# Rebalancing routed-expert weighting between GpSimd and VectorE, with a reordered start-up on TensorE and VectorE

A Trainium2 kernel in raw Bass, reviewed for correctness before it was run.

## The reference

~~~python
import numpy as np
import jax
import jax.numpy as jnp
def _softmax(x, axis=-1):
    return jax.nn.softmax(x, axis=axis)
def _gelu(x):
    return jax.nn.gelu(x, approximate=True)
def _silu(x):
    return jax.nn.silu(x)
def _sigmoid(x):
    return jax.nn.sigmoid(x)
def _layernorm(x, axis=-1, eps=1e-05):
    m = jnp.mean(x, axis=axis, keepdims=True)
    v = jnp.var(x, axis=axis, keepdims=True)
    return (x - m) / jnp.sqrt(v + eps)
def _scatter_add(tgt, idx, src, axis=0):
    return tgt.at[idx].add(src)
def _segment_sum(src, seg, n):
    return jax.ops.segment_sum(src, seg, n)
kernel_name = 'mk_macaron_d1_jaxref_r8_ceed17'
def setup_inputs(seed: int=0):
    np.random.seed(seed)
    _w = jnp.asarray
    def _L0_attn_setup():
        import jax, jax.numpy as jnp
        import numpy as np
        D_MODEL = 128
        N_HEADS = 32
        HEAD_DIM = D_MODEL // N_HEADS
        EPS = 1e-05
        key = jax.random.key(seed)
        ks = jax.random.split(key, 6)
        B, S = (2, 256)
        scale = 1.0 / np.sqrt(D_MODEL)
        return {'x': jax.random.normal(ks[0], (B, S, D_MODEL), dtype=jnp.float32), 'Wqkv_w': jax.random.normal(ks[1], (3 * D_MODEL, D_MODEL), dtype=jnp.float32) * scale, 'Wqkv_b': jax.random.normal(ks[2], (3 * D_MODEL,), dtype=jnp.float32) * 0.01, 'gn_w': jnp.ones((D_MODEL,), dtype=jnp.float32), 'gn_b': jnp.zeros((D_MODEL,), dtype=jnp.float32), 'out_w': jax.random.normal(ks[3], (D_MODEL, D_MODEL), dtype=jnp.float32) * scale, 'out_b': jax.random.normal(ks[4], (D_MODEL,), dtype=jnp.float32) * 0.01}
    _L0_attn_in = _L0_attn_setup()
    def _L0_ffn_setup():
        import jax, jax.numpy as jnp
        import numpy as np
        B, S, D = (1, 256, 128)
        E, F = (16, 128)
        NG, TKG, K = (4, 2, 4)
        NSH = 2
        SCALE = 2.5
        STD = 0.02
        EPG = E // NG
        def _route(x_flat, router_w, bias):
            logits = x_flat.astype(jnp.float32) @ router_w.T
            scores = jax.nn.sigmoid(logits)
            s = scores + bias[None, :]
            sg = s.reshape(-1, NG, EPG)
            group_score = jax.lax.top_k(sg, 2)[0].sum(-1)
            gidx = jax.lax.top_k(group_score, TKG)[1]
            gmask = jnp.sum(jax.nn.one_hot(gidx, NG, dtype=jnp.float32), axis=1) > 0
            emask = jnp.repeat(gmask, EPG, axis=1)
            masked = jnp.where(emask, s, -1.0)
            topk_idx = jax.lax.top_k(masked, K)[1]
            tw = jnp.take_along_axis(scores, topk_idx, axis=1)
            tw = tw / (tw.sum(-1, keepdims=True) + 1e-20)
            tw = tw * SCALE
            return (topk_idx, tw)
        key = jax.random.key(seed)
        ks = jax.random.split(key, 8)
        return {'hidden_states': jax.random.normal(ks[0], (B, S, D), jnp.float32), 'router_w': jax.random.normal(ks[1], (E, D), jnp.float32) * STD, 'bias': jnp.zeros((E,), jnp.float32), 'gate_w': jax.random.normal(ks[2], (E, D, F), jnp.float32) * STD, 'up_w': jax.random.normal(ks[3], (E, D, F), jnp.float32) * STD, 'down_w': jax.random.normal(ks[4], (E, F, D), jnp.float32) * STD, 'sh_gate_w': jax.random.normal(ks[5], (D, NSH * F), jnp.float32) * STD, 'sh_up_w': jax.random.normal(ks[6], (D, NSH * F), jnp.float32) * STD, 'sh_down_w': jax.random.normal(ks[7], (NSH * F, D), jnp.float32) * STD}
    _L0_ffn_in = _L0_ffn_setup()
    _d = {'L0_attn_x': _L0_attn_in['x'], 'L0_attn_Wqkv_w': _L0_attn_in['Wqkv_w'], 'L0_attn_Wqkv_b': _L0_attn_in['Wqkv_b'], 'L0_attn_gn_w': _L0_attn_in['gn_w'], 'L0_attn_gn_b': _L0_attn_in['gn_b'], 'L0_attn_out_w': _L0_attn_in['out_w'], 'L0_attn_out_b': _L0_attn_in['out_b'], 'L0_ffn_router_w': _L0_ffn_in['router_w'], 'L0_ffn_bias': _L0_ffn_in['bias'], 'L0_ffn_gate_w': _L0_ffn_in['gate_w'], 'L0_ffn_up_w': _L0_ffn_in['up_w'], 'L0_ffn_down_w': _L0_ffn_in['down_w'], 'L0_ffn_sh_gate_w': _L0_ffn_in['sh_gate_w'], 'L0_ffn_sh_up_w': _L0_ffn_in['sh_up_w'], 'L0_ffn_sh_down_w': _L0_ffn_in['sh_down_w']}
    _x0 = _d['L0_attn_x']
    _d['L0_attn_x'] = jax.random.normal(jax.random.fold_in(jax.random.key(seed), 1), (4, 1024, 128), dtype=_x0.dtype)
    del _x0
    return _d
def reference(L0_attn_x, L0_attn_Wqkv_w, L0_attn_Wqkv_b, L0_attn_gn_w, L0_attn_gn_b, L0_attn_out_w, L0_attn_out_b, L0_ffn_router_w, L0_ffn_bias, L0_ffn_gate_w, L0_ffn_up_w, L0_ffn_down_w, L0_ffn_sh_gate_w, L0_ffn_sh_up_w, L0_ffn_sh_down_w):
    def _L0_attn_ref(x, Wqkv_w, Wqkv_b, gn_w, gn_b, out_w, out_b):
        import jax, jax.numpy as jnp
        import numpy as np
        D_MODEL = 128
        N_HEADS = 32
        HEAD_DIM = D_MODEL // N_HEADS
        EPS = 1e-05
        B, S, Dm = x.shape
        H, Dh = (N_HEADS, HEAD_DIM)
        qkv = x @ Wqkv_w.T + Wqkv_b
        qkv = qkv.reshape(B, S, 3, H, Dh)
        q, k, v = (qkv[:, :, 0], qkv[:, :, 1], qkv[:, :, 2])
        a = jnp.einsum('bthd,bshd->bhts', q, k)
        ctx = jnp.einsum('bhts,bshd->bthd', a, v)
        g = ctx.transpose(0, 2, 3, 1)
        mean = g.mean(axis=(2, 3), keepdims=True)
        var = ((g - mean) ** 2).mean(axis=(2, 3), keepdims=True)
        gh = (g - mean) * jax.lax.rsqrt(var + EPS)
        gh = gh * gn_w.reshape(H, Dh, 1) + gn_b.reshape(H, Dh, 1)
        ctx = gh.transpose(0, 3, 1, 2).reshape(B, S, Dm)
        return ctx @ out_w.T + out_b
    def _L0_ffn_ref(hidden_states, router_w, bias, gate_w, up_w, down_w, sh_gate_w, sh_up_w, sh_down_w):
        import jax, jax.numpy as jnp
        import numpy as np
        B, S, D = (1, 256, 128)
        E, F = (16, 128)
        NG, TKG, K = (4, 2, 4)
        NSH = 2
        SCALE = 2.5
        STD = 0.02
        EPG = E // NG
        def _route(x_flat, router_w, bias):
            logits = x_flat.astype(jnp.float32) @ router_w.T
            scores = jax.nn.sigmoid(logits)
            s = scores + bias[None, :]
            sg = s.reshape(-1, NG, EPG)
            group_score = jax.lax.top_k(sg, 2)[0].sum(-1)
            gidx = jax.lax.top_k(group_score, TKG)[1]
            gmask = jnp.sum(jax.nn.one_hot(gidx, NG, dtype=jnp.float32), axis=1) > 0
            emask = jnp.repeat(gmask, EPG, axis=1)
            masked = jnp.where(emask, s, -1.0)
            topk_idx = jax.lax.top_k(masked, K)[1]
            tw = jnp.take_along_axis(scores, topk_idx, axis=1)
            tw = tw / (tw.sum(-1, keepdims=True) + 1e-20)
            tw = tw * SCALE
            return (topk_idx, tw)
        x = hidden_states.reshape(-1, D)
        topk_idx, tw = _route(x, router_w, bias)
        combine = (jax.nn.one_hot(topk_idx, E, dtype=tw.dtype) * tw[..., None]).sum(1)
        h = jnp.einsum('td,edf->etf', x, gate_w)
        u = jnp.einsum('td,edf->etf', x, up_w)
        y = jnp.einsum('etf,efd->etd', jax.nn.silu(h) * u, down_w)
        routed = jnp.einsum('etd,te->td', y, combine)
        sh = jax.nn.silu(x @ sh_gate_w) * (x @ sh_up_w) @ sh_down_w
        return (routed + sh).reshape(hidden_states.shape)
    x = L0_attn_x
    x = x + 0.5 * _L0_ffn_ref(_layernorm(x, axis=-1), L0_ffn_router_w, L0_ffn_bias, L0_ffn_gate_w, L0_ffn_up_w, L0_ffn_down_w, L0_ffn_sh_gate_w, L0_ffn_sh_up_w, L0_ffn_sh_down_w)
    x = x + _L0_attn_ref(_layernorm(x, axis=-1), L0_attn_Wqkv_w, L0_attn_Wqkv_b, L0_attn_gn_w, L0_attn_gn_b, L0_attn_out_w, L0_attn_out_b)
    x = x + 0.5 * _L0_ffn_ref(_layernorm(x, axis=-1), L0_ffn_router_w, L0_ffn_bias, L0_ffn_gate_w, L0_ffn_up_w, L0_ffn_down_w, L0_ffn_sh_gate_w, L0_ffn_sh_up_w, L0_ffn_sh_down_w)
    return x
_drawn_inputs = setup_inputs
def setup_inputs(seed=0):
    import zlib
    import numpy as np
    out = dict(_drawn_inputs(seed))
    spreads = {'L0_attn_gn_w': (1.0, 0.2), 'L0_attn_gn_b': (0.0, 0.1), 'L0_ffn_bias': (0.0, 0.8)}
    factors = {'L0_attn_Wqkv_b': 8.0,
     'L0_attn_out_b': 7.93,
     'L0_ffn_router_w': 8.0,
     'L0_ffn_gate_w': 8.0,
     'L0_ffn_up_w': 8.0,
     'L0_ffn_down_w': 8.0,
     'L0_ffn_sh_gate_w': 8.0,
     'L0_ffn_sh_up_w': 8.0,
     'L0_ffn_sh_down_w': 8.0}
    for name, (base, spread) in spreads.items():
        noise = np.random.default_rng([zlib.crc32(name.encode()), seed]).standard_normal(out[name].shape)
        drawn = base * np.exp(spread * noise) if base else spread * noise
        out[name] = jnp.asarray(drawn.astype(out[name].dtype))
    for name, factor in factors.items():
        out[name] = (out[name] * factor).astype(out[name].dtype)
    return out
~~~

## The kernel before

This version passed the check below.

Parts that the change does not touch are left out, as marked.

~~~python
from contextlib import ExitStack
import concourse.bass as bass
from concourse import mybir
F32 = mybir.dt.float32
F32R = mybir.dt.float32r
U32 = mybir.dt.uint32
ALU = mybir.AluOpType
ACT = mybir.ActivationFunctionType
AX = mybir.AxisListType
P = 128
HEAD = 4
EPS = 1e-5
GROUPS, PER_GROUP = 4, 4
TOP_GROUPS, TOP_K = 2, 4
ROUTED_SCALE = 2.5
SHARED = 2
BLOCK = 512
TILES = BLOCK // P
NEAR_ZERO = 2.0 ** -24
def macaron_kernel(nc, x, Wqkv_w, Wqkv_b, gn_w, gn_b, out_w, out_b, router_w, bias,
                   gate_w, up_w, down_w, sh_gate_w, sh_up_w, sh_down_w, out):
    BATCH, SEQ, D = x.shape
    E = router_w.shape[0]
    UNITS = SHARED + E
    PAIR = 2 * UNITS
    BT = SEQ // P
    NBLK = BATCH * SEQ // BLOCK
    STEPS = 2 * NBLK
    PAIRS = STEPS // 2
    LAST = PAIRS - 1
    ATT0, ATT1 = 2, BATCH + 2
    LAG = 4
    SUS = 3
    SLOTS = 4
    POOL_WEIGHTED = (10, 13, 16)
    ESEM = 4
    CSEM = 2
    AHEAD = 10
    ROUTE_OPS = 27
    IDENT_AT = 4
    CONSTS = 12
    ATT_OPS = 20
    assert D == P and BT * P == SEQ and NBLK == 2 * BATCH and E == GROUPS * PER_GROUP
    x_v = x.rearrange("b (p j) d -> b p j d", j=BT)
    out_v = out.rearrange("b (p h j) d -> b h p j d", h=2, j=TILES)
    ctx = ExitStack()
    with ctx:
        def sb(name, shape, dt=F32):
            return ctx.enter_context(nc.sbuf_tensor(name, shape, dt))
        def pb(name):
            return ctx.enter_context(nc.psum_tensor(name, [P, 512], F32))
        def sem(name):
            return ctx.enter_context(nc.semaphore(name))
        X = sb("X", [P, BATCH * BT, P])
        W_in = sb("W_in", [P, UNITS, 3, P])
        W_hi = sb("W_hi", [P, UNITS, 3, P], F32R)
        W_lo = sb("W_lo", [P, UNITS, 3, P], F32R)
        XT = sb("XT", [P, BLOCK])
        XT_hi = sb("XT_hi", [P, 2, BLOCK], F32R)
        XT_lo = sb("XT_lo", [P, 2, BLOCK], F32R)
        S = sb("S", [P, 2, BLOCK])
        SU = sb("SU", [P, SUS, BLOCK])
        A = sb("A", [P, SLOTS, BLOCK])
        A_hi = sb("A_hi", [P, SLOTS, BLOCK], F32R)
        A_lo = sb("A_lo", [P, SLOTS, BLOCK], F32R)
        CB = sb("CB", [P, E, BLOCK])
        YT = sb("YT", [P, BLOCK])
        bst = sb("bst", [P, TILES, 6])
        parts = sb("parts", [P, 5, TILES])
        nmean = sb("nmean", [P, TILES])
        vareps = sb("vareps", [P, TILES])
        rstd = sb("rstd", [P, TILES])
        shift = sb("shift", [P, TILES])
        XN = sb("XN", [P, TILES, P])
        lg = sb("lg", [P, TILES, E])
        near = sb("near", [P, TILES, E])
        sil = sb("sil", [P, TILES, E])
        rcl = sb("rcl", [P, TILES, E])
        score = sb("score", [P, TILES, E])
        sel = sb("sel", [P, TILES, E])
        hi2 = sb("hi2", [P, TILES * GROUPS, 2])
        lo2 = sb("lo2", [P, TILES * GROUPS, 2])
        top1 = sb("top1", [P, TILES * GROUPS])
        mid = sb("mid", [P, TILES * GROUPS])
# ... lines 85 to 100 left out
        CT = sb("CT", [E * TILES, P])
        ones = sb("ones", [P, P])
        ident = sb("ident", [P, P])
        warm = sb("warm", [P, 1])
        half = sb("half", [P, BT])
# ... lines 106 to 110 left out
        RT = sb("RT", [P, E])
# ... lines 112 to 130 left out
        XA = sb("XA", [P, BT, P + 1])
        XAT = sb("XAT", [P, BT, P])
        GS = sb("GS", [P, P + 1])
# ... lines 134 to 141 left out
        AT = sb("AT", [P, P + 1])
# ... lines 143 to 159 left out
        gateP = [pb("gateP0"), pb("gateP1")]
        upP = [pb("upP0"), pb("upP1")]
        yP = pb("yP")
        prepP = pb("prepP")
        backP = pb("backP")
        attP = pb("attP")
        combT = nc.dram_tensor("combT", [STEPS, E, BLOCK], F32, kind="Internal").ap()
# ... lines 167 to 171 left out
        setup_psum, setup_sb = sem("setup_psum"), sem("setup_sb")
        gate_done, up_done, down_done = sem("gate_done"), sem("up_done"), sem("down_done")
        silu_done, mul_done = sem("silu_done"), sem("mul_done")
        weighted, pool_weighted = sem("weighted"), sem("pool_weighted")
        high_done, low_done = sem("high_done"), sem("low_done")
        y_copied, y_back, x_updated = sem("y_copied"), sem("y_back"), sem("x_updated")
        stats_seq, rstd_ready, xn_ready = sem("stats_seq"), sem("rstd_ready"), sem("xn_ready")
# ... lines 179 to 193 left out
        VE = E - len(POOL_WEIGHTED)
        POOLED = len(POOL_WEIGHTED)
        def weighted_by(step, w):
            if w in POOL_WEIGHTED:
                return pool_weighted, POOLED * step + POOL_WEIGHTED.index(w) + 1
            return weighted, VE * step + sum(v not in POOL_WEIGHTED for v in range(SHARED, w + 1))
        @block.sync
        def _(sp):
# ... lines 202 to 205 left out
            for i, w in enumerate((sh_gate_w, sh_up_w)):
                sp.dma_start(W_in[:, 0:SHARED, i, :],
                             w.rearrange("d (s f) -> d s f", s=SHARED)).then_inc(w_in[0], 16)
            sp.dma_start(W_in[:, 0:SHARED, 2, :],
                         sh_down_w.rearrange("(s f) d -> f s d", s=SHARED)).then_inc(w_in[0], 16)
            for g in range(E // ESEM):
                for i, w in enumerate((gate_w, up_w, down_w)):
# ... lines 213 to 219 left out
            for dst, src in ((Wq[:, 0:P], Wqkv_w[0:P]),
# ... lines 221 to 228 left out
                             (bob[:, :], out_b.unsqueeze(0).broadcast_to([P, P]))):
                sp.dma_start(dst, src).then_inc(small_in, 16)
            def spread_weights(t, first):
                sp.wait_ge(ct_ready, t + 1)
# ... lines 233 to 235 left out
                for g in range(E // CSEM):
                    if not first:
                        sp.wait_ge(high_done, UNITS * (t - 1) + SHARED + (g + 1) * CSEM)
                    src = combT[bass.ds(t, 1), g * CSEM:(g + 1) * CSEM, :]
                    sp.dma_start(CB[:, g * CSEM:(g + 1) * CSEM, :],
# ... lines 241 to 256 left out
        def _(pool):
# ... lines 258 to 262 left out
            def split_activations(n, slot):
                pool.wait_ge(high_done, n + 1)
                pool.tensor_tensor(A_lo[:, slot, :], A[:, slot, :], A_hi[:, slot, :].bitcast(F32),
                                   ALU.subtract).then_inc(low_done, 1)
            def step_rstd(t):
                pool.wait_ge(stats_seq, 4 * (t + 1))
# ... lines 269 to 272 left out
            def next_low(t, q):
                pool.wait_ge(xt_hi_ready, t + 1)
                pool.tensor_tensor(XT_lo[:, q, :], XT[:, :], XT_hi[:, q, :].bitcast(F32),
                                   ALU.subtract).then_inc(xt_lo_ready, 1)
            pool.memset(ident[:, :], 0.0).then_inc(const_seq, 1)
            pool.memset(half[:, :], -0.5).then_inc(const_seq, 1)
            pool.memset(ones[:, :], 1.0).then_inc(const_seq, 1)
# ... lines 280 to 287 left out
            pool.iota(enum[:, :, :, :], pattern=[[0, TILES], [1, E], [0, TOP_K]], base=0,
                      channel_multiplier=0, allow_small_or_imprecise_dtypes=True).then_inc(const_seq, 1)
            pool.wait_ge(const_seq, 9)
            pool.affine_select(out=before[:, :, :, :], in_=before[:, :, :, :], compare_op=ALU.is_ge,
# ... lines 292 to 301 left out
            def pair(p, first, attention, last):
                n = PAIR * p
                for u in range(PAIR):
                    w, s = u % UNITS, u // UNITS
                    if w in POOL_WEIGHTED:
                        pool.wait_ge(mul_done, n + u + 1)
                        pool.wait_ge(low_done, n + u + 1 - SLOTS)
                        pool.wait_ge(cb_in[(w - SHARED) // CSEM], 16 * (2 * p + s + 1))
                        pool.tensor_tensor(A[:, u % SLOTS, :], SU[:, u % SUS, :], CB[:, w - SHARED, :],
                                           ALU.mult).then_inc(pool_weighted, 1)
                    if w == 1 and not (last and s == 1):
                        step_rstd(2 * p + s + 1)
                    if w == 7 and not (last and s == 1):
                        next_low(2 * p + s + 1, (s + 1) % 2)
                    if attention and u == 5:
# ... lines 317 to 322 left out
                    if attention and u == 30:
                        pool.wait_ge(att_seq, ATT_OPS * (p - ATT0) + 15)
                        pool.tensor_tensor(grstd[:, :], gvar[:, :], half[:, 0:1],
                                           ALU.pow).then_inc(att_pow, 1)
                    if not (first and u == 0):
                        split_activations(n + u - 1, (u - 1) % SLOTS)
            for unit in range(AHEAD):
                split_low(unit)
            pair(0, True, False, False)
            for p in range(1, ATT0):
                pair(p, False, False, False)
            with pool.Fori(ATT0, ATT1) as p:
                pair(p, False, True, False)
            for p in range(ATT1, LAST):
                pair(p, False, False, False)
            pair(LAST, False, False, True)
            split_activations(PAIR * PAIRS - 1, (PAIR - 1) % SLOTS)
        @block.tensor
        def _(pe):
            def product(dst, hi_w, lo_w, hi_x, lo_x, start, stop):
                pe.matmul(dst, hi_w, hi_x, start=start, stop=False)
                pe.matmul(dst, lo_w, hi_x, start=False, stop=False)
                return pe.matmul(dst, hi_w, lo_x, start=False, stop=stop)
            def down(n, u, t):
                w = u % UNITS
                if w == 0 and not (isinstance(t, int) and t == 0):
                    pe.wait_ge(y_copied, t)
                pe.wait_ge(low_done, n + u + 1)
                product(yP[:, :], W_hi[:, w, 2, :], W_lo[:, w, 2, :], A_hi[:, u % SLOTS, :],
                        A_lo[:, u % SLOTS, :], w == 0, w == UNITS - 1).then_inc(down_done, 1)
            def transpose_back(t):
                pe.wait_ge(y_copied, t + 1)
                for j in range(TILES):
                    mm = pe.transpose(backP[:, j * P:(j + 1) * P], YT[:, j * P:(j + 1) * P], ident[:, :])
                mm.then_inc(y_back, 1)
            def transpose_next(t):
                pe.wait_ge(xn_ready, 2 * (t + 1))
                for j in range(TILES):
                    mm = pe.transpose(prepP[:, j * P:(j + 1) * P], XN[:, j, :], ident[:, :])
                mm.then_inc(xt_done, 1)
            def logits(t):
                pe.wait_ge(xt_ready, t + 1)
                for j in range(TILES):
                    mm = pe.matmul(prepP[:, j * E:(j + 1) * E], XT[:, j * P:(j + 1) * P], RT[:, :],
                                   start=True, stop=True)
                mm.then_inc(logits_done, 1)
            def transpose_weights(t):
                pe.wait_ge(route_seq, ROUTE_OPS * (t + 1))
                pe.transpose(prepP[:, 0:P], comb[:, :], ident[:, :]).then_inc(ct_done, 1)
            def attention_stage(u, b):
                v = ATT_OPS * b
# ... lines 374 to 379 left out
                if u in (12, 15):
                    g = (u - 12) // 3
                    if g == 0:
                        pe.wait_ge(x_updated, 2 * (b + ATT0))
                    else:
                        pe.wait_ge(att_act, 6 * b + 2)
                    for j in range(TILES):
                        mm = pe.transpose(backP[:, j * P:(j + 1) * P], XA[:, g * TILES + j, 0:P], ident[:, :])
                    mm.then_inc(att_pe, 1)
                if u == 16:
                    pe.wait_ge(att_act, 6 * b + 1)
                    pe.wait_ge(att_seq, v + 5)
                    pe.matmul(attP[:, 0:P], GS[:, 0:P], WvT[:, :], start=True, stop=True)
                    pe.matmul(attP[:, P:2 * P], s_row[:, :], WvT[:, :], start=True, stop=True)
                    pe.matmul(attP[:, 2 * P:3 * P], s_row[:, :], ident[:, :],
                              start=True, stop=True).then_inc(att_pe, 1)
                if u == 19:
                    pe.wait_ge(att_seq, v + 8)
                    pe.matmul(attP[:, 0:P], WkT[:, :], P1[:, :], start=True, stop=True).then_inc(att_pe, 1)
                if u == 21:
                    pe.wait_ge(att_seq, v + 10)
                    pe.matmul(attP[:, 0:P + 1], Mm[:, :], Wq[:, :], start=True, stop=True)
                    pe.matmul(attP[:, 2 * P:3 * P], Wq[:, 0:P], Mm[:, :],
                              start=True, stop=True).then_inc(att_pe, 1)
                if u == 23:
                    pe.wait_ge(att_act, 6 * b + 5)
                    pe.matmul(attP[:, 0:P + 1], Am[:, :], Gc[:, :], start=True, stop=True).then_inc(att_pe, 1)
                if u == 26:
                    pe.wait_ge(att_seq, v + 12)
                    pe.matmul(attP[:, 2 * P:2 * P + 1], blkm[:, :], chmean[:, :],
                              start=True, stop=True).then_inc(att_pe, 1)
                if u == 29:
                    pe.wait_ge(att_seq, v + 14)
                    pe.matmul(attP[:, 3 * P:3 * P + 1], blkm[:, :], dev2[:, :],
                              start=True, stop=True).then_inc(att_pe, 1)
                if u == 32:
                    pe.wait_ge(att_seq, v + 19)
                    pe.matmul(attP[:, 0:P], ATs[:, :], WoT[:, :], start=True, stop=True)
                    pe.matmul(attP[:, P:2 * P], zb[:, :], WoT[:, :], start=True, stop=True).then_inc(att_pe, 1)
                if u == 34:
                    pe.wait_ge(att_act, 6 * b + 6)
                    pe.wait_ge(att_seq, v + 20)
                    pe.wait_ge(x_updated, 2 * (b + ATT0) + 1)
                    for g, bank in enumerate((attP, backP)):
                        for j in range(TILES):
                            mm = pe.matmul(bank[:, j * P:(j + 1) * P], XAT[:, g * TILES + j, :], Bm[:, :],
                                           start=True, stop=True)
                        mm.then_inc(att_pe, 1)
            def pair(p, first, attention, last, after=False):
                n, t0 = PAIR * p, 2 * p
                for u in range(PAIR + (LAG if last else 0)):
                    w, s = u % UNITS, u // UNITS
                    if u < PAIR:
                        if first and u < UNITS:
                            if u < AHEAD:
                                pe.wait_ge(w_lo_done, u + 1)
                            else:
                                pe.wait_ge(w_lo_late, u + 1 - AHEAD)
                        if w == 0:
                            pe.wait_ge(xt_lo_ready, t0 + s + 1)
                        for i, (dst, done, left) in enumerate(((gateP[u % 2], gate_done, silu_done),
                                                               (upP[u % 2], up_done, mul_done))):
                            if not (first and u < 2):
                                pe.wait_ge(left, n + u - 1)
                            product(dst[:, :], W_hi[:, w, i, :], W_lo[:, w, i, :], XT_hi[:, s, :],
                                    XT_lo[:, s, :], True, True).then_inc(done, 1)
                    if not (first and u < LAG):
                        down(n, u - LAG, t0 + (u - LAG) // UNITS)
                    if w == 6 and not (first and s == 0):
                        if attention and s == 1:
                            pe.wait_ge(att_act, 6 * (p - ATT0) + 3)
                        if s == 0 and after:
                            pe.wait_ge(attended, 2 * (p - ATT0 + 1))
                        transpose_back(t0 + s - 1)
                    if first and u == 1:
                        transpose_weights(0)
                    if first and u == 6:
                        pe.wait_ge(small_in, 16 * 10)
                        for i, matrix in enumerate((Wk_in, Wv_in, Wo_in)):
                            mm = pe.transpose(attP[:, i * P:(i + 1) * P], matrix[:, :], ident[:, :])
                        mm.then_inc(setup_psum, 1)
                    if not (last and s >= 1):
                        if w == 5:
                            transpose_next(t0 + s + 1)
                        if w == 7:
                            logits(t0 + s + 1)
                        if w == 16:
                            transpose_weights(t0 + s + 1)
                    if attention:
                        attention_stage(u, p - ATT0)
            pe.wait_ge(const_seq, IDENT_AT)
            pe.wait_ge(router_in, 32)
            pe.transpose(attP[:, 3 * P:3 * P + E], R_in[:, :], ident[0:E, 0:E]).then_inc(setup_psum, 1)
            transpose_next(0)
            pe.wait_ge(setup_sb, 1)
            logits(0)
            pair(0, True, False, False)
            for p in range(1, ATT0):
                pair(p, False, False, False)
            with pe.Fori(ATT0, ATT1) as p:
                pair(p, False, True, False, True)
            for p in range(ATT1, LAST):
                pair(p, False, False, False, p == ATT1)
            pair(LAST, False, False, True)
            transpose_back(STEPS - 1)
        @block.scalar
        def _(act):
            def split_high(unit):
                if unit == 0:
                    act.wait_ge(w_in[0], 48)
                if unit >= SHARED and (unit - SHARED) % ESEM == 0:
                    act.wait_ge(w_in[1 + (unit - SHARED) // ESEM], 48)
                act.copy(W_hi[:, unit, :, :], W_in[:, unit, :, :]).then_inc(w_hi_done, 1)
            def copy_y(t):
                act.wait_ge(down_done, UNITS * (t + 1))
                act.copy(YT[:, :], yP[:, :]).then_inc(y_copied, 1)
            def normalise(t, blk, half_of):
                act.wait_ge(rstd_ready, 2 * (t + 1))
                for j in range(2 * half_of, 2 * half_of + 2):
                    ins = act.activation(XN[:, j, :], X[:, bass.ds(blk * TILES + j, 1), :]
                                         .rearrange("p o d -> p (o d)"), ACT.Identity,
                                         scale=rstd[:, j:j + 1], bias=shift[:, j:j + 1])
                ins.then_inc(xn_ready, 1)
            def next_high(t, q):
                act.wait_ge(xt_ready, t + 1)
                act.copy(XT_hi[:, q, :], XT[:, :]).then_inc(xt_hi_ready, 1)
            def route_silu(t):
                act.wait_ge(route_seq, ROUTE_OPS * t + 3)
                act.activation(sil[:, :, :], lg[:, :, :], ACT.Silu).then_inc(silu_route, 1)
            def copy_weights(t):
                act.wait_ge(ct_done, t + 1)
                if not (isinstance(t, int) and t == 0):
                    act.wait_ge(ct_stored, 16 * t)
                act.copy(CT[:, :], prepP[0:E * TILES, 0:P]).then_inc(ct_ready, 1)
            def attention_stage(u, b):
                if 7 <= u < 11:
                    if u == 7:
                        act.wait_ge(att_pow, 3 * b + 2)
                    for j in range(2 * (u - 7), 2 * (u - 6)):
# ... lines 519 to 526 left out
                if u in (13, 16):
                    g = (u - 13) // 3
                    act.wait_ge(att_pe, 12 * b + 2 + g)
                    act.copy(XAT[:, g * TILES:(g + 1) * TILES, :], backP[:, :]).then_inc(att_act, 1)
                if u == 22:
                    act.wait_ge(att_pe, 12 * b + 6)
# ... lines 533 to 537 left out
            def pair(p, first, attention, last):
                n, t0 = PAIR * p, 2 * p
                for u in range(PAIR + (LAG + 1 if last else 0)):
                    w, s = u % UNITS, u // UNITS
                    if w == LAG and not (first and s == 0):
                        copy_y(t0 + s - 1)
                    if u < PAIR:
                        act.wait_ge(gate_done, n + u + 1)
                        if not (first and u < 2):
                            act.wait_ge(mul_done, n + u - 1)
                        act.activation(S[:, u % 2, :], gateP[u % 2][:, :], ACT.Silu).then_inc(silu_done, 1)
                    if first and u == 1:
                        copy_weights(0)
                    if first and u == 7:
                        act.wait_ge(setup_psum, 2)
                        for i, matrix in enumerate((WkT, WvT, WoT)):
                            act.copy(matrix[:, :], attP[:, i * P:(i + 1) * P]).then_inc(setup_sb, 1)
                    if first and u + AHEAD < UNITS:
                        split_high(u + AHEAD)
                    if u <= PAIR and not (first and u == 0):
                        v = u - 1
                        if v % UNITS < SHARED:
                            act.wait_ge(mul_done, n + v + 1)
                        else:
                            act.wait_ge(*weighted_by(t0 + v // UNITS, v % UNITS))
                        if not (first and v < SLOTS):
                            act.wait_ge(down_done, n + v + 1 - SLOTS)
                        act.copy(A_hi[:, v % SLOTS, :], A[:, v % SLOTS, :]).then_inc(high_done, 1)
                    if not (last and s >= 1):
                        if w in (2, 3 if first and s == 0 else 4):
                            normalise(t0 + s + 1, 2 * ((p + s) % BATCH) + (1 - s), (w - 1) // 2)
                        if w == 6:
                            next_high(t0 + s + 1, (s + 1) % 2)
                        if w == 9:
                            route_silu(t0 + s + 1)
                        if w == 17:
                            copy_weights(t0 + s + 1)
                    if attention:
                        attention_stage(u, p - ATT0)
# ... lines 577 to 582 left out
            next_high(0, 0)
            for unit in range(SHARED):
                split_high(unit)
            route_silu(0)
            for unit in range(SHARED, AHEAD):
                split_high(unit)
            pair(0, True, False, False)
            for p in range(1, ATT0):
                pair(p, False, False, False)
            with act.Fori(ATT0, ATT1) as p:
                pair(p, False, True, False)
            for p in range(ATT1, LAST):
                pair(p, False, False, False)
            pair(LAST, False, False, True)
        @block.vector
        def _(dve):
# ... lines 599 to 626 left out
            comb_v = comb[:, 0:E * TILES].rearrange("p (e j) -> p j e", j=TILES)
            def route(t, part):
                base = ROUTE_OPS * t
                sel4 = sel[:, :, :].rearrange("p t (g i) -> p (t g) i", i=PER_GROUP)
# ... lines 631 to 666 left out
                if part == 3:
# ... lines 668 to 679 left out
                    dve.tensor_reduce(grank[:, :], gt[:, :, :, :].rearrange("p t g h -> p (t g) h"),
                                      AX.X, ALU.add).then_inc(route_seq, 1)
                if part == 4:
                    dve.wait_ge(route_seq, base + 18)
                    dve.tensor_scalar(gmask[:, :], grank[:, :], float(TOP_GROUPS), None,
# ... lines 685 to 691 left out
                    dve.scalar_tensor_tensor(mk, gm, -1.0, pk, ALU.add, ALU.add).then_inc(route_seq, 1)
                if part == 5:
                    for j in range(TILES):
                        ins = dve.max(top8[:, j, :], masked[:, j, :])
                    ins.then_inc(route_seq, 1)
                if part == 6:
                    for j in range(TILES):
                        ins = dve.max_index(idx8[:, j, :], top8[:, j, :], masked[:, j, :])
# ... lines 700 to 702 left out
                    dve.tensor_tensor(hot[:, :, :, :], enum[:, :, :, :], places,
                                      ALU.is_equal).then_inc(route_seq, 1)
                if part == 7:
                    dve.wait_ge(route_seq, base + 24)
                    dve.tensor_reduce(emask[:, :, :], hot[:, :, :, :], AX.X, ALU.add).then_inc(route_seq, 1)
# ... lines 708 to 720 left out
            def residual(t, blk):
                dve.wait_ge(y_back, t + 1)
                xb = X[:, bass.ds(blk * TILES, TILES), :].rearrange("p j d -> p (j d)")
                dve.scalar_tensor_tensor(xb, backP[:, :], 0.5, xb, ALU.mult,
                                         ALU.add).then_inc(x_updated, 1)
            def attention_stage(u, b):
# ... lines 727 to 775 left out
                if u == 30:
                    dve.wait_ge(att_pe, 12 * b + 9)
                    dve.tensor_scalar(gvar[:, :], attP[:, 3 * P:3 * P + 1], EPS, None,
                                      ALU.add).then_inc(att_seq, 1)
                if u == 31:
                    dve.wait_ge(att_pow, 3 * b + 3)
                    dve.tensor_tensor(gsc1[:, :], grstd[:, :], gw[:, :], ALU.mult).then_inc(att_seq, 1)
                    dve.wait_ge(att_seq, v + 16)
                    dve.tensor_tensor(gms[:, :], gmean[:, :], gsc1[:, :], ALU.mult)
                    dve.tensor_scalar(ATs[:, :], AT[:, 0:P], gsc1[:, :], None, ALU.mult).then_inc(att_seq, 1)
                    dve.wait_ge(att_seq, v + 17)
                    dve.tensor_tensor(gsh[:, :], gb[:, :], gms[:, :], ALU.subtract).then_inc(att_seq, 1)
                    dve.wait_ge(att_seq, v + 18)
                    dve.scalar_tensor_tensor(z1[:, :], AT[:, P:P + 1], gsc1[:, :], gsh[:, :],
                                             ALU.mult, ALU.add).then_inc(z_ready, 1)
                    dve.wait_ge(z_ready, b + 1)
                    dve.tensor_scalar(zb[:, :], ones[:, :], z1[:, :], None, ALU.mult).then_inc(att_seq, 1)
                if u == 33:
                    dve.wait_ge(att_pe, 12 * b + 10)
                    dve.wait_ge(att_act, 6 * b + 6)
                    dve.tensor_tensor(brow[:, :], attP[:, P:2 * P], bob[:, :], ALU.add).then_inc(att_seq, 1)
                if u == 34:
                    dve.wait_ge(att_seq, v + 20)
                    for g in range(BT // TILES):
                        xb = X[:, bass.ds(b * BT + g * TILES, TILES), :]
                        dve.tensor_tensor(xb, xb, brow[:, :].unsqueeze(1).broadcast_to([P, TILES, P]),
                                          ALU.add).then_inc(row_added, 1)
                if u == 35:
                    for g, bank in enumerate((attP, backP)):
                        xb = X[:, bass.ds(b * BT + g * TILES, TILES), :].rearrange("p j d -> p (j d)")
                        dve.wait_ge(att_pe, 12 * b + 11 + g)
                        dve.wait_ge(row_added, 2 * b + 1 + g)
                        dve.tensor_tensor(xb, bank[:, :], xb, ALU.add).then_inc(attended, 1)
            def weight(p, u, first):
                n, w, s = PAIR * p, u % UNITS, u // UNITS
                if w < SHARED or w in POOL_WEIGHTED:
                    return
                e = w - SHARED
                dve.wait_ge(mul_done, n + u + 1)
                if e % CSEM == 0 or w - 1 in POOL_WEIGHTED:
                    dve.wait_ge(cb_in[e // CSEM], 16 * (2 * p + s + 1))
                if not (first and u < SLOTS):
                    dve.wait_ge(low_done, n + u + 1 - SLOTS)
                dve.tensor_tensor(A[:, u % SLOTS, :], SU[:, u % SUS, :], CB[:, e, :],
                                  ALU.mult).then_inc(weighted, 1)
            def pair(p, first, attention, last):
                n, t0 = PAIR * p, 2 * p
                for u in range(PAIR):
                    w, s = u % UNITS, u // UNITS
                    if w in (13, 14) and not (last and s == 1):
                        dve.wait_ge(route_seq, ROUTE_OPS * (t0 + s + 1) + (21 if w == 13 else 22))
                    late = first and u == SHARED + 1
                    if not (first and u == 0) and not late:
                        weight(p, u - 1, first)
                    dve.wait_ge(silu_done, n + u + 1)
                    dve.wait_ge(up_done, n + u + 1)
                    if w < SHARED:
                        if not (first and u < SLOTS):
                            dve.wait_ge(low_done, n + u + 1 - SLOTS)
                        dst = A[:, u % SLOTS, :]
                    else:
                        if (w - SUS) in POOL_WEIGHTED:
                            dve.wait_ge(*weighted_by(t0 + s, w - SUS))
                        dst = SU[:, u % SUS, :]
                    dve.tensor_tensor(dst, upP[u % 2][:, :], S[:, u % 2, :], ALU.mult).then_inc(mul_done, 1)
                    if late:
                        weight(p, u - 1, first)
                    if w == 7 and not (first and s == 0):
                        residual(t0 + s - 1, 2 * ((p - 1 + s) % BATCH) + (1 - s))
                    if not (last and s == 1):
                        t, blk = t0 + s + 1, 2 * ((p + s) % BATCH) + (1 - s)
                        if w == 0:
                            if first and s == 0:
                                dve.wait_ge(x_rest, 16 * BATCH)
                            if not first:
                                dve.wait_ge(mul_done, n)
                            stats(t, blk)
                        if w == 6:
                            next_full(t)
                        if 8 <= w < 16:
                            route(t, w - 8)
                    if first and u + AHEAD < UNITS:
                        split_low(u + AHEAD)
                    if attention:
                        attention_stage(u, p - ATT0)
            dve.memset(comb[:, :], 0.0)
            dve.wait_ge(x_first, 16)
            stats(0, 0)
            next_full(0)
            dve.wait_ge(router_in, 32)
            dve.wait_ge(const_seq, CONSTS)
            dve.wait_ge(xt_hi_ready, 1)
            dve.tensor_tensor(XT_lo[:, 0, :], XT[:, :], XT_hi[:, 0, :].bitcast(F32),
                              ALU.subtract).then_inc(xt_lo_ready, 1)
            dve.tensor_scalar(blkm[:, :], blk1[:, :], 1.0 / HEAD, None, ALU.mult).then_inc(attended, 2)
            for part in range(8):
                if part in (5, 6):
                    dve.wait_ge(route_seq, 21 if part == 5 else 22)
                route(0, part)
            pair(0, True, False, False)
            for p in range(1, ATT0):
                pair(p, False, False, False)
            with dve.Fori(ATT0, ATT1) as p:
                pair(p, False, True, False)
            for p in range(ATT1, LAST):
                pair(p, False, False, False)
            pair(LAST, False, False, True)
            weight(LAST, PAIR - 1, False)
            residual(STEPS - 1, NBLK - 1)
_INS = ["L0_attn_x", "L0_attn_Wqkv_w", "L0_attn_Wqkv_b", "L0_attn_gn_w", "L0_attn_gn_b",
        "L0_attn_out_w", "L0_attn_out_b", "L0_ffn_router_w", "L0_ffn_bias", "L0_ffn_gate_w",
        "L0_ffn_up_w", "L0_ffn_down_w", "L0_ffn_sh_gate_w", "L0_ffn_sh_up_w", "L0_ffn_sh_down_w"]
_OUTS = [((4, 1024, 128), "float32")]
def kernel(**inputs):
    import numpy as _np
    import concourse.bacc as _bacc
    from concourse import mybir as _mybir
    from concourse.bass_utils import run_bass_kernel_spmd as _run
    nc = _bacc.Bacc("TRN2", target_bir_lowering=False, num_devices=1)
    arrays, args = {}, []
    for name in _INS:
        a = _np.ascontiguousarray(inputs[name])
        arrays[f"in_{name}_dram"] = a
        args.append(nc.dram_tensor(f"in_{name}_dram", a.shape, _mybir.dt.from_np(a.dtype), kind="ExternalInput").ap())
    for i, (shape, dtype) in enumerate(_OUTS):
        dt = _mybir.dt.from_np(_np.dtype(dtype))
        args.append(nc.dram_tensor(f"out_{i}_dram", shape, dt, kind="ExternalOutput").ap())
    macaron_kernel(nc, *args)
    r = _run(nc, [arrays], core_ids=[0])
    got = tuple(r.results[0][f"out_{i}_dram"] for i in range(len(_OUTS)))
    return got[0]
~~~

## The change

The change moves a fourth routed unit per step from VectorE to GpSimd and places the GpSimd units evenly at every other position, so VectorE has less to do in the loop. At start-up it runs dummy transposes so that TensorE is busy before the first real products. It also issues the first gate-up multiply in the middle of the first routing pass, and moves the first transpose of the combine weights one unit later, so that TensorE can go on with unit 2 while routing finishes.

~~~diff
--- before.py
+++ after.py
@@ -31,12 +31,13 @@
     ATT0, ATT1 = 2, BATCH + 2
     LAG = 4
     SUS = 3
     SLOTS = 4
-    POOL_WEIGHTED = (10, 13, 16)
+    POOL_WEIGHTED = (8, 10, 12, 14)
     ESEM = 4
     CSEM = 2
     AHEAD = 10
+    WARM = (10, 32)
     ROUTE_OPS = 27
     IDENT_AT = 4
     CONSTS = 12
     ATT_OPS = 20
@@ -450,9 +451,9 @@
                             pe.wait_ge(att_act, 6 * (p - ATT0) + 3)
                         if s == 0 and after:
                             pe.wait_ge(attended, 2 * (p - ATT0 + 1))
                         transpose_back(t0 + s - 1)
-                    if first and u == 1:
+                    if first and u == 2:
                         transpose_weights(0)
                     if first and u == 6:
                         pe.wait_ge(small_in, 16 * 10)
                         for i, matrix in enumerate((Wk_in, Wv_in, Wo_in)):
@@ -466,11 +467,16 @@
                         if w == 16:
                             transpose_weights(t0 + s + 1)
                     if attention:
                         attention_stage(u, p - ATT0)
+            def warm_up(transposes):
+                for _ in range(transposes):
+                    pe.transpose(backP[:, 0:P], ident[:, :], ident[:, :])
             pe.wait_ge(const_seq, IDENT_AT)
+            warm_up(WARM[0])
             pe.wait_ge(router_in, 32)
             pe.transpose(attP[:, 3 * P:3 * P + E], R_in[:, :], ident[0:E, 0:E]).then_inc(setup_psum, 1)
+            warm_up(WARM[1])
             transpose_next(0)
             pe.wait_ge(setup_sb, 1)
             logits(0)
             pair(0, True, False, False)
@@ -817,8 +823,21 @@
                 if not (first and u < SLOTS):
                     dve.wait_ge(low_done, n + u + 1 - SLOTS)
                 dve.tensor_tensor(A[:, u % SLOTS, :], SU[:, u % SUS, :], CB[:, e, :],
                                   ALU.mult).then_inc(weighted, 1)
+            def multiply(p, u, first):
+                n, w, s = PAIR * p, u % UNITS, u // UNITS
+                dve.wait_ge(silu_done, n + u + 1)
+                dve.wait_ge(up_done, n + u + 1)
+                if w < SHARED:
+                    if not (first and u < SLOTS):
+                        dve.wait_ge(low_done, n + u + 1 - SLOTS)
+                    dst = A[:, u % SLOTS, :]
+                else:
+                    if (w - SUS) in POOL_WEIGHTED:
+                        dve.wait_ge(*weighted_by(2 * p + s, w - SUS))
+                    dst = SU[:, u % SUS, :]
+                dve.tensor_tensor(dst, upP[u % 2][:, :], S[:, u % 2, :], ALU.mult).then_inc(mul_done, 1)
             def pair(p, first, attention, last):
                 n, t0 = PAIR * p, 2 * p
                 for u in range(PAIR):
                     w, s = u % UNITS, u // UNITS
@@ -826,19 +845,10 @@
                         dve.wait_ge(route_seq, ROUTE_OPS * (t0 + s + 1) + (21 if w == 13 else 22))
                     late = first and u == SHARED + 1
                     if not (first and u == 0) and not late:
                         weight(p, u - 1, first)
-                    dve.wait_ge(silu_done, n + u + 1)
-                    dve.wait_ge(up_done, n + u + 1)
-                    if w < SHARED:
-                        if not (first and u < SLOTS):
-                            dve.wait_ge(low_done, n + u + 1 - SLOTS)
-                        dst = A[:, u % SLOTS, :]
-                    else:
-                        if (w - SUS) in POOL_WEIGHTED:
-                            dve.wait_ge(*weighted_by(t0 + s, w - SUS))
-                        dst = SU[:, u % SUS, :]
-                    dve.tensor_tensor(dst, upP[u % 2][:, :], S[:, u % 2, :], ALU.mult).then_inc(mul_done, 1)
+                    if not (first and u == 0):
+                        multiply(p, u, first)
                     if late:
                         weight(p, u - 1, first)
                     if w == 7 and not (first and s == 0):
                         residual(t0 + s - 1, 2 * ((p - 1 + s) % BATCH) + (1 - s))
@@ -871,8 +881,10 @@
             for part in range(8):
                 if part in (5, 6):
                     dve.wait_ge(route_seq, 21 if part == 5 else 22)
                 route(0, part)
+                if part == 4:
+                    multiply(0, 0, True)
             pair(0, True, False, False)
             for p in range(1, ATT0):
                 pair(p, False, False, False)
             with dve.Fori(ATT0, ATT1) as p:
~~~

## The check

The check is the build for the chip, then a run in the instruction-level simulator with its race detector on. The run must end, and the outputs must be finite and agree with the reference within bounds. The ways it can end:

A. it passes
B. a data race: two accesses to the same memory (SBUF, PSUM or DRAM) that nothing orders, a PSUM bank conflict among them
C. a semaphore race: a wait that different increments can meet, or an increment or clear that is not ordered with a wait and can change what the wait sees
D. deadlock or hang: instructions wait on each other for ever, whether the build finds the cycle, the simulator stops, or the run times out
E. NaN or inf turns up in an output or on the way
F. wrong values: finite, but they differ from the reference by more than the check allows
G. a read of memory that was never written or still holds another tile's data, or an access out of bounds
H. the build refuses the kernel: no space, an operand or instruction that the hardware rules do not allow, or a check of the builder such as low-precision accumulation
I. the chip stops the program with an error

## The review, before the run

**SU reuse with `POOL_WEIGHTED = (8, 10, 12, 14)`.** SU has three slots, and 18 and 36 are multiples of 3, so unit w takes slot w % 3 in every step. GpSimd reads SU for units 8, 10, 12 and 14. The next writers of those slots are the multiplies of 11, 13, 15 and 17. Each meets `if (w - SUS) in POOL_WEIGHTED` and waits on `weighted_by`. The largest is 14 + 3 = 17, so no reuse crosses into the next step, where w - 3 would miss the set. Slots rewritten by units 2, 3 and 4 were last read by VectorE (17, 15, 16). Safe.

**Counts.** `VE` becomes 12 and `POOLED` 4, both derived from the tuple. `weighted_by(t, 14)` gives 4t + 4 and `weighted_by(t, 17)` gives 12t + 12, matching the increments per step. At u = 0 of a later pair, v = -1 maps to step t0 - 1, unit 17, as before.

**CB.** Groups of two are (8,9), (10,11), (12,13) and (14,15). GpSimd waits `cb_in` for its even unit. VectorE waits for the odd one through `w - 1 in POOL_WEIGHTED`. Unit 16 is now VectorE's and waits because e = 14 is even; unit 17 follows it on the same engine. The refill waits on `high_done` of the group's second unit, which follows both readers.

**A, A_hi, A_lo.** Both writers of A wait `low_done` for unit u - 4. At its iteration u GpSimd has already issued the low split of unit u - 2, so this cannot block on itself. The ScalarE wait on `pool_weighted` precedes its copy, and the low split waits on `high_done`.

**Cycles in the loop.** GpSimd's unit 8 needs only multiply 8, older low splits and CB. At u = 30 it weights unit 12, then waits for `att_seq` 15, which VectorE gives in iteration 30 without needing GpSimd. VectorE waits `att_pow` only in iteration 31. No cycle.

**Start-up.** `multiply(0, 0, True)` after part 4 needs `silu_done` 1 and `up_done` 1. ScalarE reaches that Silu after `route_silu(0)`, which needs only `route_seq` 3, and after weight splits that need only DMA. TensorE's unit 0 needs `w_lo_done` 1 and `xt_lo_ready` 1, both produced without routing parts 5 to 7.

TensorE now issues unit 2 before `transpose_weights(0)`. Its gate waits `silu_done` 1 and its up waits `mul_done` 1. The early multiply supplies the second; without it routing would still end first, so there is no cycle either way. ScalarE still does `copy_weights(0)` at u = 1, blocked until TensorE's u = 2. That work needs `w_lo_done` 3, fed by a split issued before the pair. ScalarE normalises step 1 only afterwards, so `xn_ready` 4 still protects `prepP`.

The multiply is skipped in the pair by `if not (first and u == 0)`, so `mul_done` counts each unit once. It touches A slot 0, S slot 0 and upP0, none used by routing.

**Warm-up.** 42 transposes write `backP[:, 0:P]` after `IDENT_AT`, the same wait that already guarded the full `ident`. The next writer is TensorE itself in `transpose_back(0)`, and VectorE reads only after `y_back`. No other engine touches that bank meanwhile, and no accumulation group is open in it.

**Least trusted place.** A pooled unit's `weight()` returns before `dve.wait_ge(mul_done, n + u + 1)`, which also proved earlier VectorE work complete. That wait disappears from iterations 9, 13, 15, 27, 31 and 33. What is lost is small: `up_done` of unit u still implies multiply u - 2.

Routing does not lean on the lost wait: its prologue copy runs without it, guarded by its own `route_seq` waits. Attention at u = 31 is ordered by `att_pow`, and at u = 33 by `att_pe`, behind `att_seq` 19. The unseen attention stages are the residue of doubt, though the visible ones use explicit waits.

**Numerics and build.** The same fp32 products run on another engine. Shapes, allocations and semaphores are unchanged.

Chances: A 0.89, B 0.05, C 0.01, D 0.025, E 0.005, F 0.01, G 0.005, H 0.005, I 0.

Forecast: A

## The result

The version passed the check.

## Which parts matter

Each of these was run through the same check:

- the change without its part at lines 35 to 35 (from `POOL_WEIGHTED = (10, 13, 16)`) of the kernel before: passed the check
- the change without its part at lines 830 to 875 (from `dve.wait_ge(silu_done, n + u + 1)`) of the kernel before: passed the check

## Why

The version passed as a whole. Two runs with a part left out also passed: one kept `POOL_WEIGHTED = (10, 13, 16)` with the new start-up, the other kept the multiply inline with no early call in the prologue. Neither part is needed to rescue the other.

**SU slots.** With `SUS = 3`, GpSimd reads units 8, 10, 12 and 14, and the next writers of those slots are multiplies 11, 13, 15 and 17. Each meets `if (w - SUS) in POOL_WEIGHTED` and waits on `pool_weighted`. No pooled unit plus three leaves the step. In the listing this wait is a second guard: ScalarE waits for unit 8's `pool_weighted` before its copy of unit 8, and issues Silu 11, whose `silu_done` multiply 11 needs, after that copy.

**CB groups.** All four pooled units are the even member of their pair, and GpSimd waits on `cb_in` for each of its own units. VectorE weights 9, 11, 13 and 15 and waits through `or w - 1 in POOL_WEIGHTED`. Drop that clause and those reads have no direct wait on their DMA (not run). The refill waits on `high_done` of the pair's second unit, and ScalarE makes those copies in order after `weighted_by`.

**Counts.** `VE = E - len(POOL_WEIGHTED)` and `POOLED` give 12 and 4 per step. `weighted_by` ends each step at 12t + 12 and 4t + 4, which matches the increments.

**The early multiply.** `multiply(0, 0, True)` stands after routing part 4. ScalarE's first unit Silu follows `route_silu(0)`, which needs only `route_seq` 3. Had the call stood ahead of the routing loop, VectorE would wait for `silu_done` 1 before raising `route_seq`. ScalarE would wait at `route_silu(0)`, ahead of that Silu in its code, for `route_seq` 3: a deadlock (not run).

`if not (first and u == 0)` keeps the pair from repeating the multiply. A repeat would bring `mul_done` to 2 before multiply 1, and ScalarE's copy of unit 1 could read A slot 1 too soon (not run).

**The moved transpose.** At u = 2 TensorE first issues unit 2, whose gate needs `silu_done` 1 and whose up product needs `mul_done` 1; then it runs `transpose_weights(0)`. ScalarE issues Silu 0 and Silu 1 before it stops in `copy_weights(0)`. The second left-out run confirms that the move does not depend on the early multiply: routing then ends before multiply 0, and TensorE merely waits longer.

The room is limited. At `u == 4`, TensorE's gate 4 would stand ahead of the transpose and wait for `silu_done` 3. ScalarE's `copy_weights(0)` stands ahead of Silu 2 and would wait for that transpose's `ct_done`: a deadlock (not run).

`prepP` stays safe. ScalarE normalises step 1 after `copy_weights(0)`, and `transpose_next(1)` waits for `xn_ready` 4.

**Warm-up.** The 42 transposes write `backP[:, 0:P]` after `pe.wait_ge(const_seq, IDENT_AT)`. TensorE itself writes the bank next, in `transpose_back(0)`, and in the listing VectorE first reads it after `y_back`.

**Not settled.** No run isolates the warm-up or the move to `u == 2`. Several attention stages are left out of the listing, so only the two runs with the new tuple, the whole one and the second left-out one, cover their ordering now that VectorE's `mul_done` wait is gone from iterations 9, 13, 15, 27, 31 and 33. None of the runs reports a time.

## On a chip

The pass says nothing of the warm-up's benefit: the Trainium skill's page "TensorE: Matmul & The Clock Gate" states that transpose mode does not count as busy time for the clock gate in the usual way, so 42 transposes may not raise the clock. The skill's page "VectorE: DVE Perf Modes" says that the DRAIN emitted after every DVE op does not make a same-engine read after write safe; no chip run is shown.

## The review in hindsight

The forecast was right. The deciding step was to rederive the slot and group arithmetic for the new tuple, then to follow the start-up as three programs in order. Its remark on the moved transpose, "without it routing would still end first, so there is no cycle either way", is borne out by the run without the early multiply.

One statement is too strong. The review says that VectorE gives `att_seq` 15 in iteration 30 "without needing GpSimd". In that iteration `weight()` handles unit 29 and waits for `low_done` n + 26, which GpSimd raises. Multiply 30 also needs Silu 30, which ScalarE issues after waiting for GpSimd's unit 28. The conclusion stands, because GpSimd issues that split at its u = 26 and unit 28 at its u = 28, both before its u = 30.

The review also closed the start-up cycle without measuring how far the transpose could move before it deadlocks. That margin is the more useful thing to know for the next edit.

The doubt it kept, the vanished `mul_done` waits, was fairly weighed. Before the run, only lines left out of the listing could have closed it.

## What to carry to other kernels

When a list of units moves work between engines, recompute for the new list every modulus and pairing that the code assumes: slot reuse, shared DMA groups, the wrap into the next step, and the semaphore totals. When an instruction moves along one engine's program, write down what each engine issues before it blocks, and find how far the move could go before the waits close a cycle. Look also for waits that vanish as a side effect; the Trainium skill's "VectorE: DVE Perf Modes" says that a same-engine read after write needs more than program order.
